# A change to a kernel

A Trainium2 kernel in raw Bass. Each change is traced through the code before it is run; then its result is given, and at the end why.

## The inputs

The reference program's inputs, by name, type and shape:

~~~text
L0_attn_x: float32 [4, 512, 256]
L0_attn_Wx: float32 [512, 256]
L0_attn_Wz: float32 [512, 256]
L0_attn_WB: float32 [8192, 256]
L0_attn_WC: float32 [8192, 256]
L0_attn_Wdt: float32 [64, 256]
L0_attn_Wlam: float32 [64, 256]
L0_attn_Wth: float32 [4096, 256]
L0_attn_A_log: float32 [64]
L0_attn_Bn_w: float32 [128]
L0_attn_Cn_w: float32 [128]
L0_attn_B_bias: float32 [64, 128]
L0_attn_C_bias: float32 [64, 128]
L0_attn_Wout: float32 [256, 512]
L0_ffn_Wr: float32 [64, 256]
L0_ffn_Wg: float32 [64, 256, 96]
L0_ffn_Wu: float32 [64, 256, 96]
L0_ffn_Wd: float32 [64, 96, 256]
~~~

## The kernel

This version passes the check below. Parts that the changes do not touch are left out, as marked.

~~~python
from contextlib import ExitStack
import numpy as np
import concourse.bass as bass
from concourse import mybir
F32 = mybir.dt.float32
F32R = mybir.dt.float32r
ALU = mybir.AluOpType
ACT = mybir.ActivationFunctionType
AX_X = mybir.AxisListType.X
P = 128
BATCH, SEQ, D = 4, 512, 256
KD = D // P
NE, NI, TOPK = 64, 96, 8
GE = 4
GT = GE * NI // P
NG = NE // GE
GW = 3 * GT * D
PIECE = GW // GT
NT = NG * GT
TT = SEQ // P
LAG = 2
NH, HP, NS = 64, 8, 128
NP = NH // 2
CL = 64
NC = SEQ // CL
DIN = NH * HP
KI = DIN // P
UN = 4
PW = 2 * HP
ROWW = 2 * SEQ + NC
BCW, THW = 4 * KD * P, KD * P
EPS_LN, EPS_NORM = 1e-5, 1e-6
MAGIC = 12582912.0
TWO_PI = 6.283185
class Event:
    unit = 1
    def __init__(self, all_events, ctx, nc, name, ahead=0):
        self.sem, self.ahead = ctx.enter_context(nc.semaphore(name)), 1 + ahead
        all_events.append(self)
    def give_ahead(self, eng):
        eng.sem_inc(self.sem, self.ahead)
    def wait(self, eng, count):
        if isinstance(count, int) and count + self.ahead <= 1:
            return
        eng.wait_ge(self.sem, count * self.unit + self.ahead)
    def hold(self, eng, count):
        self.wait(eng, count)
        eng.nop(nofuse=True)
    def mark(self, ins):
        ins.then_inc(self.sem, self.unit)
class Arrival(Event):
    unit = 16
def split_matmul(e, dst, pairs, start, stop):
    n, c, ins = len(pairs) * 3, 0, None
    for (ah, al), (mh, ml) in pairs:
        for a, m in ((ah, mh), (al, mh), (ah, ml)):
            ins = e.matmul(dst, a, m, start=start and c == 0, stop=stop and c == n - 1,
                           skip_group_check=not (start and stop))
            c += 1
    return ins
def build(nc, x_in, w_ffn, w_router, w_bc, w_th, w_x, w_z, w_dtl, w_dth, a_log, w_out, bias_in, norm_w_in,
          sel_ffn_in, ident_in, cst_in, out):
    with ExitStack() as ctx:
        events = []
        def ev(name, ahead=0):
            return Event(events, ctx, nc, name, ahead)
        def arr(name):
            return Arrival(events, ctx, nc, name)
        def sb_in(c):
            return lambda name, shape, dt=F32: c.enter_context(nc.sbuf_tensor(name, shape, dt))
        bank = [ctx.enter_context(nc.psum_tensor(f"bank{i}", [P, SEQ], F32)) for i in range(8)]
        sb = sb_in(ctx)
        xT = sb("xT", [P, KD, SEQ])
        xn = sb("xn", [P, KD, SEQ + 2])
        xh, xl = sb("xh", [P, KD, SEQ], F32R), sb("xl", [P, KD, SEQ], F32R)
        xc, sq = sb("xc", [P, KD, SEQ]), sb("sq", [P, KD, SEQ])
        std, rstd = sb("std", [P, TT]), sb("rstd", [P, TT])
        eps_ln, eps_nm, magic, half_pi = (sb(n, [P, 1]) for n in ("eps_ln", "eps_nm", "magic", "half_pi"))
        mean_w = sb("mean_w", [P, P])
        zero_w = sb("zero_w", [P, P], F32R)
        ident = sb("ident", [P, P])
        wr_sb = sb("wr_sb", [P, KD, NE])
        CST = {}
# ... lines 84 to 88 left out
        cst = sb("cst", [P, at_col])
        constant = lambda n: cst[:, CST[n][0]:CST[n][0] + CST[n][1]]
        row_sel = sb("row_sel", [P, P], F32R)
        one_hot = sb("one_hot", [P, P + 6], F32R)
# ... lines 93 to 95 left out
            sel_raw = sb("sel_raw", [2 * GE, GT, P])
            lmax, wsum, wrec = sb("lmax", [P, TT]), sb("wsum", [P, TT]), sb("wrec", [P, TT])
            lg, ex, rest, wsel, comb = (sb(n, [P, TT, NE]) for n in ("lg", "ex", "rest", "wsel", "comb"))
            top = sb("top", [P, TT, TOPK])
            comb_h, comb_l = sb("comb_h", [NE, SEQ], F32R), sb("comb_l", [NE, SEQ], F32R)
            comb_rows = [sb(f"comb_rows{i}", [2 * GE, SEQ], F32R) for i in range(2)]
            w_raw = [sb(f"w_raw{i}", [P, GW]) for i in range(2)]
            w_hi = [sb(f"w_hi{i}", [P, GW], F32R) for i in range(2)]
            w_lo = [sb(f"w_lo{i}", [P, GW], F32R) for i in range(2)]
            sg, h1, hf = ([sb(f"{n}{i}", [P, SEQ]) for i in range(2)] for n in ("sg", "h1_", "hf"))
            h_hi = [sb(f"h_hi{i}", [P, SEQ], F32R) for i in range(3)]
            h_lo = [sb(f"h_lo{i}", [P, SEQ], F32R) for i in range(3)]
        comb_dram = nc.dram_tensor("comb_dram", [NE, 2, SEQ], F32R, kind="Internal").ap().bitcast(F32)
        attn_ctx = ctx
        sb = sb_in(attn_ctx)
        xbc = [sb(f"xbc{i}", [P, 4, SEQ]) for i in range(4)]
        rot = [sb(f"rot{i}", [P, 4, SEQ]) for i in range(2)]
        tmp = sb("tmp", [P, 4, SEQ])
        sn, cs = ([sb(f"{n}{i}", [P, SEQ]) for i in range(2)] for n in ("sn", "cs"))
        ths, turns, nfr = (sb(n, [P, SEQ]) for n in ("ths", "turns", "nfr"))
        sqt = sb("sqt", [P, 2, SEQ])
        sqs = sb("sqs", [P, 2, SEQ])
        sq_hi, sq_lo = sb("sq_hi", [P, 2, SEQ], F32R), sb("sq_lo", [P, 2, SEQ], F32R)
        btr = sb("btr", [P, 2, SEQ])
        x1, x2 = sb("x1", [P, NH, TT, HP]), sb("x2", [P, NH, TT, HP])
# ... lines 121 to 140 left out
        rc_in, rc, rc_hi, rc_lo = sb("rc_in", [P, 32]), sb("rc", [P, 32]), sb("rc_hi", [P, 32], F32R), sb("rc_lo", [P, 32], F32R)
        dks = [xc[:, i, :] for i in range(2)]
        m1, m2 = sq[:, 0, :], sq[:, 1, :]
        one, cum = sb("one", [P, 1]), sb("cum", [P, SEQ])
# ... lines 145 to 162 left out
        row_dram = nc.dram_tensor("row_dram", [NP, 4, ROWW], F32R, kind="Internal").ap().bitcast(F32)
        rr_dram = [nc.dram_tensor(f"rr_dram{i}", [2, 8, SEQ], F32R, kind="Internal").ap().bitcast(F32) for i in range(2)]
        a_const, a_x, a_out = arr("a_const"), arr("a_x"), arr("a_out")
        a_wraw = [arr(f"a_wraw{i}") for i in range(2)]
        a_combw, a_comb = arr("a_combw"), [arr(f"a_comb{i}") for i in range(2)]
        e_init, e_phase = ev("e_init"), ev("e_phase")
        e_mean, e_xc, e_sq, e_var, e_std, e_rstd, e_xn, e_xh, e_xl = (
            ev(n) for n in "e_mean e_xc e_sq e_var e_std e_rstd e_xn e_xh e_xl".split())
        e_lg, e_sub, e_ex, e_chain, e_comb, e_ct, e_ch, e_cl = (
            ev(n) for n in "e_lg e_sub e_ex e_chain e_comb e_ct e_ch e_cl".split())
        e_hz = ev("e_hz")
        e_g, e_u, e_cb, e_down = ev("e_g"), ev("e_u"), ev("e_cb", 2 * GT), ev("e_down")
        e_silu, e_h1, e_h = ev("e_silu", 2), ev("e_h1", 2), ev("e_h", 2)
        e_hh, e_hl = ev("e_hh", LAG), ev("e_hl", LAG)
        e_wA, e_wP = ev("e_wA"), ev("e_wP")
        PHASES = 3
        def end_phase(e, n):
            e_phase.mark(e.drain())
            e_phase.hold(e, 5 * (n + 1))
        def ln_pe(e, r):
            for k in range(KD):
                ins = e.matmul(bank[2][:, :], mean_w[:, :], xT[:, k, :], start=k == 0, stop=k == KD - 1)
            e_mean.mark(ins)
            e_sq.wait(e, r + 1)
            for t in range(TT):
                for k in range(KD):
                    ins = e.matmul(bank[3][:, t:t + 1], sq[:, k, t * P:(t + 1) * P], mean_w[:, 0:1], start=k == 0, stop=k == KD - 1)
            e_var.mark(ins)
            e_rstd.wait(e, r + 1)
            for t in range(TT):
                ins = e.matmul(bank[2][:, t * P:(t + 1) * P], rstd[:, t:t + 1].to_broadcast([P, P]), ident[:, :], start=True, stop=True)
            e_rb.mark(ins)
        e_rb = ev("e_rb")
        def ln_dve(e, r, between):
            e_mean.wait(e, r + 1)
            for k in range(KD):
                ins = e.tensor_tensor(xc[:, k, :], xT[:, k, :], bank[2][:, :], ALU.subtract)
            e_xc.mark(ins)
            between()
            e_std.wait(e, r + 1)
            e_rstd.mark(e.reciprocal(rstd[:, :], std[:, :]))
            e_rb.wait(e, r + 1)
            for k in range(KD):
                e_xn.mark(e.tensor_tensor(xn[:, k, 0:SEQ], xc[:, k, :], bank[2][:, :], ALU.mult))
            for k in range(KD):
                e_xh.wait(e, KD * r + k + 1)
                e_xl.mark(e.tensor_tensor(xl[:, k, :], xn[:, k, 0:SEQ], xh[:, k, :].bitcast(F32), ALU.subtract))
        def ln_act(e, r, between):
            e_xc.wait(e, r + 1)
            e_sq.mark(e.activation(sq[:, :, :], xc[:, :, :], ACT.Square))
            e_var.wait(e, r + 1)
            e_std.mark(e.activation(std[:, :], bank[3][:, 0:TT], ACT.Sqrt, bias=eps_ln[:, 0:1]))
            between()
            for k in range(KD):
                e_xn.wait(e, KD * r + k + 1)
                e_xh.mark(e.activation(xh[:, k, :], xn[:, k, 0:SEQ], ACT.Copy))
        lgb, ctb = bank[6], bank[7]
        def router_pe(e, f, r):
            e_xn.wait(e, KD * (r + 1))
            for t in range(TT):
                for k in range(KD):
                    ins = e.matmul(lgb[:, t * NE:(t + 1) * NE], xn[:, k, t * P:(t + 1) * P], wr_sb[:, k, :],
                                   start=k == 0, stop=k == KD - 1)
            e_lg.mark(ins)
        def comb_pe(e, f):
            e_comb.hold(e, f + 1)
            for t in range(TT):
                ins = e.transpose(ctb[0:NE, t * P:(t + 1) * P], comb[:, t, :], ident[:, :])
            e_ct.mark(ins)
        CHAIN = 9
        def router_dve(e, f):
            n = [0]
            def step(ins):
                e_chain.mark(ins)
                n[0] += 1
                e_chain.hold(e, f * CHAIN + n[0])
            logits = lgb[:, 0:TT * NE].rearrange("p (t n) -> p t n", t=TT)
            wide = lambda a: a[:, :].unsqueeze(2).to_broadcast([P, TT, NE])
            e_lg.wait(e, f + 1)
            step(e.tensor_reduce(lmax[:, :], logits, AX_X, ALU.max))
            e_sub.mark(e.tensor_tensor(lg[:, :, :], logits, wide(lmax), ALU.subtract))
            e_ex.hold(e, f + 1)
            for t in range(TT):
                ins = e.max(top[:, t, :], ex[:, t, :])
            step(ins)
            for t in range(TT):
                step(e.match_replace(rest[:, t, :], top[:, t, :], ex[:, t, :], -1.0))
            step(e.scalar_tensor_tensor(wsel[:, :, :], rest[:, :, :], 0.0, ex[:, :, :], ALU.is_lt, ALU.mult))
            step(e.tensor_reduce(wsum[:, :], wsel[:, :, :], AX_X, ALU.add))
            step(e.reciprocal(wrec[:, :], wsum[:, :]))
            assert n[0] == CHAIN
            e_comb.mark(e.tensor_tensor(comb[:, :, :], wsel[:, :, :], wide(wrec), ALU.mult))
        def comb_dve(e, f):
            e_ch.wait(e, f + 1)
            e_cl.mark(e.tensor_tensor(comb_l[:, :], ctb[0:NE, :], comb_h[:, :].bitcast(F32), ALU.subtract))
        def router_act(e, f):
            e_sub.wait(e, f + 1)
            e_ex.mark(e.activation(ex[:, :, :], lg[:, :, :], ACT.Exp))
        def comb_act(e, f):
            e_ct.wait(e, f + 1)
            e_ch.mark(e.activation(comb_h[:, :], ctb[0:NE, :], ACT.Copy))
        def router_sp(e, f):
            e_ch.hold(e, f + 1)
            a_combw.mark(e.dma_start(comb_dram[:, 0, :], comb_h[:, :].bitcast(F32)))
            e_cl.hold(e, f + 1)
            a_combw.mark(e.dma_start(comb_dram[:, 1, :], comb_l[:, :].bitcast(F32)))
            a_combw.hold(e, 2 * (f + 1))
        DOWNS = NT + LAG
        SPLITS = NG * GT
# ... lines 272 to 275 left out
        def each_group(e, f, body):
            for g in range(2):
                body(g, f * NG + g, 0, True, False)
            with e.Fori(1, NG // 2 - 1) as it:
                for g in range(2):
                    body(g, f * NG + it * 2 + g, it, False, False)
            for g in range(2):
                body(g, f * NG + NG - 2 + g, NG // 2 - 1, False, True)
        def ffn_pe(e, f):
            e_hz.wait(e, f + 1)
            for m in range(KD):
                e.matmul(bank[m][:, :], zero_w[:, :], xh[:, 0, :], start=True, stop=False, skip_group_check=True)
            def down(i):
                for m in range(KD):
                    ins = split_matmul(e, bank[m][:, :],
                                       [((wd(w_hi[i // GT], i % GT, m), wd(w_lo[i // GT], i % GT, m)),
                                         (h_hi[i % 3][:, :], h_lo[i % 3][:, :]))], False, False)
                e_down.mark(ins)
            def group(g, G, it, first, last):
                def gate_up(i):
                    T = G * GT + i
                    s = (g * GT + i) % 2
                    e_silu.wait(e, T + 1 - 2)
                    e_g.mark(split_matmul(e, bank[2 + s][:, :],
                                          [((wg(w_hi[g], k, i), wg(w_lo[g], k, i)), (xh[:, k, :], xl[:, k, :]))
                                           for k in range(KD)], True, True))
                    e_h1.wait(e, T + 1 - 2)
                    e_u.mark(split_matmul(e, bank[4 + s][:, :],
                                          [((wu(w_hi[g], k, i), wu(w_lo[g], k, i)), (xh[:, k, :], xl[:, k, :]))
                                           for k in range(KD)], True, True))
                for i in range(GT):
                    T = G * GT + i
                    s = (g * GT + i) % 2
                    if i == 0:
                        e_wP.wait(e, GT * G + 2)
                    if i == LAG:
                        e_wP.wait(e, GT * G + 3)
                    if first and g == 0:
                        if i == 0:
                            gate_up(0)
                            gate_up(1)
                            comb_pe(e, f)
                            for n in range(LAG):
                                down(2 * GT - LAG + n)
                        if i == 2:
                            gate_up(2)
                    else:
                        gate_up(i)
                    if i == 0:
                        a_comb[g].wait(e, f * (NG // 2) + it + 1)
                    e_h.wait(e, T + 1 - 2)
                    e_cb.mark(e.matmul(bank[6 + s][:, :], sel[:, i, :], comb_rows[g][:, :], start=True, stop=True))
                    if not (first and g == 0 and i < LAG):
                        e_hl.wait(e, T + 1 - LAG)
                        down((g * GT + i - LAG) % (2 * GT))
            each_group(e, f, group)
            for j in range(LAG):
                e_hl.wait(e, (f + 1) * NT - LAG + j + 1)
                down(2 * GT - LAG + j)
        def ffn_start_act(e, f):
            a_wraw[0].wait(e, f * (NG // 2) + 1)
            for i in range(GT):
                e_wA.mark(e.activation(piece(w_hi[0], i), piece(w_raw[0], i), ACT.Copy))
        def ffn_act(e, f):
            def silu(T, s):
                e_g.wait(e, T + 1)
                e_h1.wait(e, T + 1 - 2)
                e_silu.mark(e.activation(sg[s][:, :], bank[2 + s][:, :], ACT.Silu))
            def group(g, G, it, first, last):
                for i in range(GT):
                    T = G * GT + i
                    s = (g * GT + i) % 2
                    tau = (it * 2 + g) * GT + i
                    if first and g == 0 and i < 2:
                        if i == 0:
                            silu(T, 0)
                            silu(T + 1, 1)
                            comb_act(e, f)
                    else:
                        silu(T, s)
                    e_h.wait(e, T + 1)
                    e_down.wait(e, f * DOWNS + tau)
                    e_hh.mark(e.activation(h_hi[(g * GT + i) % 3][:, :], hf[s][:, :], ACT.Copy))
                    if last and g:
                        continue
                    nx = 1 - g
                    a_wraw[nx].wait(e, f * (NG // 2) + it + 1 + g)
                    if i < 2:
                        e_u.wait(e, GT * G)
                    else:
                        e_down.wait(e, f * DOWNS + (it * 2 + g) * GT + LAG)
                    e_wA.mark(e.activation(piece(w_hi[nx], i), piece(w_raw[nx], i), ACT.Copy))
            each_group(e, f, group)
        def ffn_pool(e, f):
            def lo(s, i):
                e_wP.mark(e.tensor_tensor(piece(w_lo[s], i), piece(w_raw[s], i), piece(w_hi[s], i).bitcast(F32), ALU.subtract))
            for i in range(GT):
                e_wA.wait(e, f * SPLITS + i + 1)
                lo(0, i)
            def group(g, G, it, first, last):
                if not (last and g):
                    for i in range(GT):
                        e_wA.wait(e, GT * (G + 1) + i + 1)
                        lo(1 - g, i)
            each_group(e, f, group)
        def ffn_start_dve(e, f):
            for m in range(KD):
                for i in range(GT - LAG, GT):
                    e.memset(wd(w_hi[1], i, m).bitcast(F32), 0.0)
                    e.memset(wd(w_lo[1], i, m).bitcast(F32), 0.0)
            for sl in range(3 - LAG, 3):
                e.memset(h_hi[sl][:, :].bitcast(F32), 0.0)
                ins = e.memset(h_lo[sl][:, :].bitcast(F32), 0.0)
            e_hz.mark(ins)
        def ffn_dve(e, f):
            def group(g, G, it, first, last):
                for i in range(GT):
                    T = G * GT + i
                    s = (g * GT + i) % 2
                    e_silu.wait(e, T + 1)
                    e_u.wait(e, T + 1)
                    e_h1.mark(e.tensor_tensor(h1[s][:, :], sg[s][:, :], bank[4 + s][:, :], ALU.mult))
                    if first and g == 0 and i == 0:
                        comb_dve(e, f)
                    e_cb.wait(e, T + 1)
                    e_h1.wait(e, T + 1)
                    e_h.mark(e.tensor_tensor(hf[s][:, :], h1[s][:, :], bank[6 + s][:, :], ALU.mult))
                    e_hh.wait(e, T + 1)
                    e_hl.mark(e.tensor_tensor(h_lo[(g * GT + i) % 3][:, :], hf[s][:, :],
                                              h_hi[(g * GT + i) % 3][:, :].bitcast(F32), ALU.subtract))
            each_group(e, f, group)
            e_down.wait(e, (f + 1) * DOWNS)
            for m in range(KD):
                e.scalar_tensor_tensor(xT[:, m, :], bank[m][:, :], 0.5, xT[:, m, :], ALU.mult, ALU.add)
        def ffn_load_sp(e, f):
            for g in range(2):
                a_wraw[g].mark(e.dma_start(w_raw[g][:, :], w_ffn[g]))
        def ffn_sp(e, f):
            def group(g, G, it, first, last):
                e_cb.wait(e, GT * (G - 1))
                n = it * 2 + g
                src = comb_dram[n * GE:(n + 1) * GE] if last else comb_dram[bass.ds(n * GE, GE), :, :]
                a_comb[g].mark(e.dma_start(comb_rows[g][:, :].bitcast(F32), src.rearrange("n h t -> (n h) t")))
                if not last:
                    e_wP.wait(e, GT * (G + 1))
                    a_wraw[g].mark(e.dma_start(w_raw[g][:, :], w_ffn[bass.ds(n + 2, 1), :, :].rearrange("a p c -> (a p) c")))
            each_group(e, f, group)
        a_r1, a_r2, a_roww = arr("a_r1"), arr("a_r2"), arr("a_roww")
# ... lines 424 to 436 left out
        W = [bank[4], bank[5], bank[6], bank[7]]
        XBANK = [bank[0], bank[1]]
        SSB, YB = bank[2], bank[3]
        pair_w = lambda w, i, k: w[:, (i * KD + k) * P:(i * KD + k + 1) * P]
        xpair = [(xh[:, k, :], xl[:, k, :]) for k in range(KD)]
        y4 = lambda a: a.rearrange("p (k h d) -> p k h d", k=NC, h=2 * UN)
        xbanks = [bank[3], W[3], W[0], W[1]]
        def prep_pe(e, b):
            def inner(t):
                for k in range(KD):
                    ins = e.matmul(xbanks[t][:, :], xn[:, k, t * P:(t + 1) * P], wx_sb[:, k, :], start=k == 0, stop=k == KD - 1)
                e_p2.mark(ins)
# ... lines 449 to 507 left out
        PREP_STEPS = 10
# ... lines 509 to 516 left out
            def step(ins):
                e_pd.mark(ins)
                n[0] += 1
                e_pd.wait(e, b * PREP_STEPS + n[0])
# ... lines 521 to 565 left out
        def attn_load_sp(e, b):
            for s in range(2):
                a_th[s].mark(e.dma_start(th_raw[s][:, :], w_th[s]))
                a_wb[s].mark(e.dma_start(wb_raw[s][:, :], w_bc[s]))
            for dst, src in ((wx_sb, w_x), (wdtl_sb, w_dtl), (wdth_sb, w_dth),
                             (bias, bias_in), (norm_w, norm_w_in), (neg_a, a_log)):
                a_aw.mark(e.dma_start(dst[:], src))
        def early_sp(e, b):
            e_tP.hold(e, b * NP + 1)
            a_th[0].mark(e.dma_start(th_raw[0][:, :], w_th[2]))
            for i in range(2):
                e_bP.hold(e, b * NP + 1 + i)
                a_wb[i].mark(e.dma_start(wb_raw[i][:, :], w_bc[2 + i]))
        def attn_start_act(e, b):
            st_act(e, b * NP, 0, b * (NP // 2) + 1)
            sb_act(e, b * NP, 0, b * (NP // 2) + 1)
            sb_act(e, b * NP + 1, 1, b * (NP // 2) + 1)
# ... lines 583 to 597 left out
        def T_pe(e, m, j):
            e_tP.wait(e, m + 1)
            e_bt.wait(e, 2 * (m - 2))
            e_th.mark(split_matmul(e, W[2][:, :], [((pair_w(th_hi[j % 2], 0, k), pair_w(th_lo[j % 2], 0, k)), xpair[k])
                                                   for k in range(KD)], True, True))
            e_H.wait(e, m - 2)
            r = slice(32 * (j % 4), 32 * (j % 4) + 4)
            e_dtb.mark(e.matmul(W[3][:, :], row_sel[r, :], rows[r, 0:SEQ], start=True, stop=True))
        def T_dve1(e, m, j):
            e_ths.wait(e, m + 1)
            e_dtb.wait(e, m + 1)
            e_nfr.wait(e, m)
            e_tu.mark(e.tensor_tensor(turns[:, :], ths[:, :], W[3][:, :], ALU.mult))
            e_tu.wait(e, m + 1)
            e_cum.mark(e.tensor_tensor_scan(cum[:, :], ones, turns[:, :], 0.0, ALU.mult, ALU.add))
        def T_dve2(e, m, j):
            e_rnd.wait(e, m + 1)
            e_cs.wait(e, m)
            e_cum.wait(e, m + 1)
            e_nfr.mark(e.scalar_tensor_tensor(nfr[:, :], rnd[:, :], MAGIC, cum[:, :], ALU.subtract, ALU.subtract))
        def T_act1(e, m, j):
            e_th.wait(e, m + 1)
            e_tu.wait(e, m)
            e_cs.wait(e, m)
            e_ths.mark(e.activation(ths[:, :], W[2][:, :], ACT.Copy, scale=float(1 / (2 * np.pi))))
        def T_act2(e, m, j):
            e_cum.wait(e, m + 1)
            e_nfr.wait(e, m)
            e_rnd.mark(e.activation(rnd[:, :], cum[:, :], ACT.Identity, bias=magic[:, 0:1]))
        def T_act3(e, m, j):
            e_nfr.wait(e, m + 1)
            e_t.wait(e, 2 * (m - 1))
            e_afr.mark(e.activation(afr[:, :], nfr[:, :], ACT.Abs))
            e.activation(sn[j % 2][:, :], nfr[:, :], ACT.Sin, scale=-TWO_PI)
            e_afr.wait(e, m + 1)
            e_cs.mark(e.activation(cs[j % 2][:, :], afr[:, :], ACT.Sin, scale=-TWO_PI, bias=half_pi[:, 0:1]))
        def A_pe(e, m, j, parts=range(4)):
            if parts[0] == 0:
                e_bP.wait(e, m + 1)
            for i in parts:
                e_X.wait(e, 4 * m + i - 1)
                e_pj.mark(split_matmul(e, XBANK[i % 2][:, :],
                                       [((pair_w(wb_hi[j % 2], i, k), pair_w(wb_lo[j % 2], i, k)), xpair[k])
                                        for k in range(KD)], True, True))
        def ss_pe(e, m, j):
            if j % 2 == 0:
                e_sr.wait(e, m // 2 if isinstance(m, int) else m >> 1)
            for ty in range(2):
                e_sql.wait(e, 2 * m + ty + 1)
                c = (j % 2) * 2 + ty
                for part in (sq_hi, sq_lo):
                    ins = e.matmul(SSB[:, :], one_hot[:, 6 - 2 * c:6 - 2 * c + P], part[:, ty, :],
                                   start=c == 0 and part is sq_hi, stop=c == 3 and part is sq_lo, skip_group_check=True)
                e_ssm.mark(ins)
        def A_act(e, m, j, parts=range(4)):
            if parts[0] == 0:
                e_t.wait(e, 2 * (m - 3))
            for i in parts:
                e_pj.wait(e, 4 * m + i + 1)
                e.activation(xbc[j % 4][:, i, :], XBANK[i % 2][:, :], ACT.Copy)
                if i % 2 == 0:
                    e_sqs.wait(e, 2 * m + i // 2)
                e_X.mark(e.activation(sqt[:, i % 2, :], XBANK[i % 2][:, :], ACT.Square))
        def A_pool(e, m, types=range(2)):
            for ty in types:
                e_X.wait(e, 4 * m + 2 * ty + 2)
                e_sql.wait(e, 2 * (m - 1) + ty + 1)
                e_sqs.mark(e.tensor_tensor(sqs[:, ty, :], sqt[:, 0, :], sqt[:, 1, :], ALU.add))
        def sq_act(e, m, types=range(2)):
            for ty in types:
                e_sqs.wait(e, 2 * m + ty + 1)
                e_ssm.wait(e, 2 * (m - 1) + ty + 1)
                e_sqh.mark(e.activation(sq_hi[:, ty, :], sqs[:, ty, :], ACT.Copy))
        def sq_pool(e, m, types=range(2)):
            for ty in types:
                e_sqh.wait(e, 2 * m + ty + 1)
                e_sql.mark(e.tensor_tensor(sq_lo[:, ty, :], sqs[:, ty, :], sq_hi[:, ty, :].bitcast(F32), ALU.subtract))
        e_sqh, e_sql = ev("e_sqh"), ev("e_sql", 2)
        def split_act(e, s, m, evA, free, arrival, raw, hi, n):
            arrival[s].wait(e, n)
            free()
            evA.mark(e.activation(hi[s][:, :], raw[s][:, :], ACT.Copy))
        def sb_act(e, m, j, cnt):
            a_wb[j % 2].wait(e, cnt)
            e_pj.wait(e, 4 * (m - 1))
            e_bA.mark(e.activation(wb_hi[j % 2][:, :], wb_raw[j % 2][:, :], ACT.Copy))
        def sb_pool(e, m, j):
            e_bA.wait(e, m + 1)
            e_bP.mark(e.tensor_tensor(wb_lo[j % 2][:, :], wb_raw[j % 2][:, :], wb_hi[j % 2][:, :].bitcast(F32), ALU.subtract))
        def st_act(e, m, j, cnt):
            a_th[j % 2].wait(e, cnt)
            e_th.wait(e, m - 1)
            e_tA.mark(e.activation(th_hi[j % 2][:, :], th_raw[j % 2][:, :], ACT.Copy))
        def st_pool(e, m, j):
            e_tA.wait(e, m + 1)
            e_tP.mark(e.tensor_tensor(th_lo[j % 2][:, :], th_raw[j % 2][:, :], th_hi[j % 2][:, :].bitcast(F32), ALU.subtract))
        def R_act(e, gm):
            e_ssm.wait(e, 4 * (gm + 1))
            a_r1.wait(e, gm)
            e_sr.mark(e.activation(stdr[:, :], SSB[0:8, :], ACT.Sqrt, scale=1.0 / NS, bias=eps_nm[0:8, 0:1]))
        def R_dve(e, gm):
            a_r1.wait(e, gm + 1)
            a_r2.wait(e, 2 * gm)
            e_rc.mark(e.reciprocal(rc[:, :], rc_in[:, :]))
            e_rc.wait(e, 2 * gm + 1)
            e_rc.mark(e.tensor_copy(rc_hi[:, :], rc[:, :]))
            e_rc.wait(e, 2 * gm + 2)
            e_rl.mark(e.tensor_tensor(rc_lo[:, :], rc[:, :], rc_hi[:, :].bitcast(F32), ALU.subtract))
        e_rc = ev("e_rc")
        def R_sp(e, gm, par, cnt):
            e_sr.hold(e, gm + 1)
            e_rl.hold(e, gm)
            a_r1.mark(e.dma_start(rc_in[:, :], stdr[:, :].rearrange("r (c w) -> r c w", w=32)))
            e_rl.hold(e, gm + 1)
            for hl, src in ((0, rc_hi), (1, rc_lo)):
                dst = rr_dram[par][hl].rearrange("r (c w) -> (r c) w", w=32)
                a_r2.mark(e.dma_start(dst, src[:, :].bitcast(F32)))
            a_r2.hold(e, 2 * (gm + 1))
            e_rC.hold(e, 2 * (gm - 1))
            for a in range(2):
                src = rr_dram[par].rearrange("h (g a) t -> a h g t", a=2)[a]
                a_rr[par].mark(e.dma_start(rrow[32 * par + 2 * a:32 * par + 2 * a + 2, :, :].bitcast(F32), src))
        def F_pe(e, n, j, cnt):
            par = (j // 2) % 2
            if j % 2 == 0:
                a_rr[par].wait(e, 2 * cnt)
            e_M.wait(e, n - 1)
            r = slice(32 * par, 32 * par + 4)
            for ty, evt in ((0, e_rB), (1, e_rC)):
                evt.mark(e.matmul(W[ty][:, :], row_sel[r, :], rrow[r, (j % 2) * 2 + ty, :], start=True, stop=True))
        def F_pe2(e, n, j, with_T):
            e_ths.wait(e, n + 2 if with_T else n + 1)
            r = slice(32 * j, 32 * j + 4)
            e_aB.mark(e.matmul(W[2][:, :], row_sel[r, :], rows[r, SEQ:2 * SEQ], start=True, stop=True))
        def F_dve1(e, n, j):
            e_X.wait(e, 4 * (n + 1))
            for ty, src, dst in ((0, e_rB, e_xb), (1, e_rC, e_xcc)):
                src.wait(e, n + 1)
                for i in (2 * ty, 2 * ty + 1):
                    ins = e.scalar_tensor_tensor(xbc[j][:, i, :], xbc[j][:, i, :], norm_w[:, i:i + 1], W[ty][:, :], ALU.mult, ALU.mult)
                dst.mark(ins)
        def F_dve2(e, n, j):
            p2, dk = j % 2, dks[j % 2]
            e_aB.wait(e, n + 1)
            e_M.wait(e, n - 1)
            e_D.mark(e.tensor_tensor_scan(dk, constant("shift_mask"), W[2][:, :], 0.0, ALU.add, ALU.mult))
            e_D.wait(e, n + 1)
            e_xp.wait(e, n + 1)
            e_S.wait(e, n - 1)
            dend = dk.rearrange("p (c w) -> p c w", w=CL)[:, :, CL - 1:CL].to_broadcast([P, 2 * TT, PW])
            e_xw.mark(e.scalar_tensor_tensor(xwp[p2][:, :].rearrange("p (c w) -> p c w", w=PW), dend, constant("last_row"),
                                             x1p[j][:, :].rearrange("p (c w) -> p c w", w=PW), ALU.add, ALU.mult))
# ... lines 750 to 762 left out
        def F_pool(e, n, j, types):
            R = rot[j % 2]
            for ty in types:
                e_t.wait(e, 2 * n + ty + 1)
                e.tensor_tensor(R[:, 2 * ty, :], R[:, 2 * ty, :], tmp[:, 2 * ty, :], ALU.subtract)
                ins = e.tensor_tensor(R[:, 2 * ty + 1, :], R[:, 2 * ty + 1, :], tmp[:, 2 * ty + 1, :], ALU.add)
            if ty == 1:
                e_R.mark(ins)
        def XP_pool(e, n, j, q):
            e_Y.wait(e, n - 3)
            mask = constant("chunk_mask").rearrange("p (c k d) -> p c k d", c=2 * TT, k=2)
            for dst, src in ((x1p, x1), (x2p, x2)):
                v = src[:, bass.ds(2 * q, 2) if not isinstance(q, int) else slice(2 * q, 2 * q + 2), :, :]
                v = v.rearrange("p a t d -> p (a t) d").unsqueeze(2).to_broadcast([P, 2 * TT, 2, HP])
                ins = e.tensor_tensor(dst[j % 4][:, :].rearrange("p (c k d) -> p c k d", c=2 * TT, k=2), v, mask, ALU.mult)
            e_xp.mark(ins)
        def K1_pe(e, p, j, with_F, with_T):
            R = rot[j % 2]
# ... lines 781 to 798 left out
        def K_act(e, p, j):
            for eo in range(2):
                e_bte.wait(e, 2 * p + eo + 1)
                e_S.wait(e, p)
                e_bt.mark(e.activation(btr[:, eo, :], W[1 + eo][:, :], ACT.Copy))
        def K_dve1(e, p, j):
            e_G.wait(e, p + 1)
            e_D.wait(e, p + 1)
            e_Y.wait(e, p)
            half, dk = slice(0, SEQ // 2), dks[j % 2]
            for a in range(2):
                g, c = W[3 if a == 0 else 0][:, half], slice(a * SEQ // 2, (a + 1) * SEQ // 2)
                e.tensor_tensor(m1[:, c], g, dk[:, c], ALU.mult)
                ins = e.tensor_tensor(m2[:, c], g, constant("diag_mask")[:, c], ALU.mult)
            e_M.mark(ins)
        def K2_pe(e, p, j):
# ... lines 815 to 818 left out
            S = W[3]
# ... lines 820 to 828 left out
        def K_dve2(e, p, j):
            e_S.wait(e, p + 1)
            e_Y.wait(e, p)
            v = lambda a: a.rearrange("p (c k) -> p c k", k=NC)[:, :, 1:NC]
            e_sm.mark(e.tensor_tensor(v(st_in[:, :]), v(W[3][:, 0:256]),
                                      constant("head_mask").rearrange("p (c k) -> p c k", k=NC - 1), ALU.mult))
            e_sm.wait(e, p + 1)
            e_H.mark(e.tensor_tensor_scan(st[:, :], W[3][:, 256:512], st_in[:, :], 0.0, ALU.mult, ALU.add))
        def Y_pe(e, p, j, yev):
# ... lines 838 to 840 left out
            c16 = slice(PW * j, PW * j + PW)
            c4 = lambda a: a.rearrange("p (c k d) -> p c k d", k=2, d=HP)
            for a in range(2):
                for t in range(TT):
# ... lines 845 to 853 left out
        def Y_dve(e, p, q4, n):
# ... lines 855 to 857 left out
            else:
                dec, cols = decay_t[CL:P, :, bass.ds(q4, UN), :], bass.ds(q4 * PW, UN * PW)
            dec = dec.rearrange("p k q a -> p k (q a)").unsqueeze(3).to_broadcast([CL, NC, 2 * UN, HP])
            e_ym.mark(e.tensor_tensor(y4(ytmp), y4(YB[CL:P, :]), dec, ALU.mult))
            e_ym.wait(e, n + 1)
            for h in range(2):
                of = lambda a: a.rearrange("p (t h w) -> p t h w", t=TT, h=2)[:, :, h, :]
                ins = e.tensor_tensor(ysb[h * CL:(h + 1) * CL, :, cols], of(ytmp), of(YB[0:CL, :]), ALU.add)
            e_yev.mark(ins)
        e_ym = ev("e_ym")
        def turn(eng, e, b, it, first, last):
            N, Q = b * NP + it * UN, it * UN
            NB = NP // UN
            for j in range(UN):
                n, q, p = N + j, Q + j, N + j - 1
                jp = (j - 1) % UN
                T = not (last and j == UN - 1)
                A = not last or j == 0
                SS = not last or j <= 1
                RG = j % 2 == 1 and not (last and j == 3)
                K = not (first and j == 0)
                gm = b * (NP // 2) + it * 2 + j // 2
                if eng == "pe":
                    if first and j == 1:
                        e_D.wait(e, n)
                    if T:
                        a_rows[(j + 1) % 4].wait(e, b * NB + it + 1 + (j == 3))
                        T_pe(e, n + 1, j + 1)
                    F_pe(e, n, j, b * NB + it + 1)
                    if A:
                        A_pe(e, n + 3, j + 3, [0])
                    F_pe2(e, n, j, T)
                    if A:
                        A_pe(e, n + 3, j + 3, [1])
                    if SS:
                        ss_pe(e, n + 2, j)
                    if K:
                        K1_pe(e, p, jp, True, T)
                    if A:
                        A_pe(e, n + 3, j + 3, [2])
                    if K:
                        K2_pe(e, p, jp)
                    if A:
                        A_pe(e, n + 3, j + 3, [3])
                    if K:
                        Y_pe(e, p, jp, b * NB + it)
                elif eng == "act":
                    if T:
# ... lines 906 to 908 left out
                    if not (last and j >= 2):
                        st_act(e, n + 2, j, b * (NP // 2) + it * 2 + 2 + j // 2)
                    if A:
                        A_act(e, n + 3, j + 3, [0])
                    if not last:
                        sb_act(e, n + 4, j, b * (NP // 2) + it * 2 + 3 + j // 2)
                    if T:
                        T_act2(e, n + 1, j + 1)
# ... lines 917 to 964 left out
                elif eng == "sp":
                    if not (last and j >= 2):
                        e_S.hold(e, n - 1)
                        s = (j + 2) % 4
                        src = row_dram[q + 2] if isinstance(q, int) else row_dram[bass.ds(q + 2, 1)].rearrange("a r w -> (a r) w")
                        a_rows[s].mark(e.dma_start(rows[32 * s:32 * s + 4, :].bitcast(F32), src))
                    if not (last and j >= 1):
                        e_tP.hold(e, n + 2)
                        src = w_th[q + 3] if isinstance(q, int) else w_th[bass.ds(q + 3, 1)].rearrange("a p w -> (a p) w")
                        a_th[(j + 1) % 2].mark(e.dma_start(th_raw[(j + 1) % 2][:, :], src))
                    if not last:
                        e_bP.hold(e, n + 3)
                        src = w_bc[q + 4] if isinstance(q, int) else w_bc[bass.ds(q + 4, 1)].rearrange("a p w -> (a p) w")
                        a_wb[j % 2].mark(e.dma_start(wb_raw[j % 2][:, :], src))
                    if RG:
                        R_sp(e, gm + 1, (j // 2 + 1) % 2, b * NB + it + 1)
        def pairs(eng, e, b):
            N, NB = b * NP, NP // UN
            G = b * (NP // 2)
            if eng == "pe":
                e_p3.wait(e, 3 * b + 3)
                e_x12.wait(e, b + 1)
                a_rows[0].wait(e, b * NB + 1)
                T_pe(e, N, 0)
                e_tu.wait(e, N + 1)
            elif eng == "act":
                R_act(e, G)
                st_act(e, N + 1, 1, G + 1)
                A_act(e, N + 2, 2)
                sb_act(e, N + 3, 1, G + 2)
                T_act1(e, N, 0)
                T_act2(e, N, 0)
                T_act3(e, N, 0)
                sq_act(e, N + 2, [0])
            elif eng == "pool":
                st_pool(e, N, 0)
                sb_pool(e, N, 0)
                sb_pool(e, N + 1, 1)
                A_pool(e, N)
                sb_pool(e, N + 2, 0)
                sq_pool(e, N)
                A_pool(e, N + 1)
                sq_pool(e, N + 1)
                e_x12.wait(e, b + 1)
                XP_pool(e, N, 0, 0)
                st_pool(e, N + 1, 1)
                A_pool(e, N + 2)
                sb_pool(e, N + 3, 1)
                sq_pool(e, N + 2, [0])
            elif eng == "dve":
                T_dve1(e, N, 0)
                T_dve2(e, N, 0)
                R_dve(e, G)
            elif eng == "sp":
                R_sp(e, G, 0, b * NB + 1)
            turn(eng, e, b, 0, True, False)
            with e.Fori(1, NB - 1) as it:
                turn(eng, e, b, it, False, False)
            turn(eng, e, b, NB - 1, False, True)
            if eng == "sp":
                e_t.hold(e, 2 * (N + NP - 3))
                a_tw.mark(e.dma_start(wz_sb, w_z))
                a_tw.mark(e.dma_start(wo_sb, w_out))
            p, j = N + NP - 1, UN - 1
            if eng == "pe":
                K1_pe(e, p, j, False, False)
                K2_pe(e, p, j)
                Y_pe(e, p, j, 0)
            elif eng == "act":
                K_act(e, p, j)
            elif eng == "dve":
                K_dve1(e, p, j)
                K_dve2(e, p, j)
                Y_dve(e, p, NP - UN, b * NB + NB - 1)
        def tail_pe(e, b):
            a_tw.wait(e, 2 * (b + 1))
            for f in range(KI):
                for k in range(KD):
                    ins = e.matmul(bank[4 + f][:, :], wz_sb[:, k, f * P:(f + 1) * P], xn[:, k, 0:SEQ], start=k == 0, stop=k == KD - 1)
                e_z.mark(ins)
            e_yev.wait(e, (b + 1) * (NP // UN))
            for f in range(KI):
                for t in range(TT):
                    ins = e.transpose(bank[f][:, t * P:(t + 1) * P], ysb[:, t, f * P:(f + 1) * P], ident[:, :])
                e_yT.mark(ins)
            e_gt.wait(e, KI * (b + 1))
            for m in range(KD):
                for f in range(KI):
                    ins = e.matmul(bank[4 + m][:, :], wo_sb[:, f, m * P:(m + 1) * P], gated[:, f, :], start=f == 0, stop=f == KI - 1)
                e_o.mark(ins)
        def tail_act(e, b):
            e_Y.wait(e, (b + 1) * NP)
            for f in range(KI):
                e_z.wait(e, KI * b + f + 1)
                e_sz.mark(e.activation(silu_z[:, f, :], bank[4 + f][:, :], ACT.Silu))
        def tail_dve(e, b):
            for f in range(KI):
                e_sz.wait(e, KI * b + f + 1)
                e_yT.wait(e, KI * b + f + 1)
                e_gt.mark(e.tensor_tensor(gated[:, f, :], silu_z[:, f, :], bank[f][:, :], ALU.mult))
            for m in range(KD):
                e_o.wait(e, KD * b + m + 1)
                e.tensor_tensor(xT[:, m, :], xT[:, m, :], bank[4 + m][:, :], ALU.add)
        NCONST = 4
        block = ctx.enter_context(nc.Block())
        def give_ahead(e, n):
            for v in events[n::5]:
                v.give_ahead(e)
        @block.tensor
        def _(e):
            give_ahead(e, 0)
            a_const.wait(e, NCONST)
            e_init.wait(e, 3)
            with e.Fori(0, BATCH) as b:
                a_x.wait(e, b + 1)
                ln_pe(e, 3 * b)
                router_pe(e, 2 * b, 3 * b)
                e_xl.wait(e, KD * (3 * b + 1))
                ffn_pe(e, 2 * b)
                end_phase(e, PHASES * b)
                ln_pe(e, 3 * b + 1)
                e_xn.wait(e, KD * (3 * b + 2))
                prep_pe(e, b)
                pairs("pe", e, b)
                tail_pe(e, b)
                end_phase(e, PHASES * b + 1)
                ln_pe(e, 3 * b + 2)
                router_pe(e, 2 * b + 1, 3 * b + 2)
                e_xl.wait(e, KD * (3 * b + 3))
                ffn_pe(e, 2 * b + 1)
                end_phase(e, PHASES * b + 2)
        @block.scalar
        def _(e):
            give_ahead(e, 1)
            a_const.wait(e, NCONST)
            e.activation(sel[:, :, :], sel_raw[:, :, :], ACT.Copy)
            e.activation(one_hot[:, :], constant("one_hot"), ACT.Copy)
            e_init.mark(e.activation(row_sel[:, :], constant("row_sel"), ACT.Copy))
            e_init.wait(e, 3)
            with e.Fori(0, BATCH) as b:
                ln_act(e, 3 * b, lambda: ffn_start_act(e, 2 * b))
                router_act(e, 2 * b)
                ffn_act(e, 2 * b)
                end_phase(e, PHASES * b)
                ln_act(e, 3 * b + 1, lambda: attn_start_act(e, b))
                prep_act(e, b)
                pairs("act", e, b)
                tail_act(e, b)
                end_phase(e, PHASES * b + 1)
                ln_act(e, 3 * b + 2, lambda: ffn_start_act(e, 2 * b + 1))
                router_act(e, 2 * b + 1)
                ffn_act(e, 2 * b + 1)
                end_phase(e, PHASES * b + 2)
        @block.gpsimd
        def _(e):
            give_ahead(e, 2)
            e.memset(zero_w[:, :].bitcast(F32), 0.0)
            e.memset(mean_w[:, :], 1.0 / D)
            e.memset(xn[:, :, SEQ:], 0.0)
            e.memset(eps_nm[:, :], EPS_NORM)
            e.memset(magic[:, :], MAGIC)
            e.memset(half_pi[:, :], float(np.pi / 2))
            e_init.mark(e.memset(eps_ln[:, :], EPS_LN))
            with e.Fori(0, BATCH) as b:
                ffn_pool(e, 2 * b)
                end_phase(e, PHASES * b)
                pairs("pool", e, b)
                end_phase(e, PHASES * b + 1)
                ffn_pool(e, 2 * b + 1)
                end_phase(e, PHASES * b + 2)
        @block.vector
        def _(e):
            give_ahead(e, 3)
            e_init.mark(e.memset(top[:, :, :], 0.0))
            with e.Fori(0, BATCH) as b:
                ln_dve(e, 3 * b, lambda: ffn_start_dve(e, 2 * b))
                router_dve(e, 2 * b)
                ffn_dve(e, 2 * b)
                end_phase(e, PHASES * b)
                ln_dve(e, 3 * b + 1, lambda: None)
                a_aw.wait(e, 6 * (b + 1))
                prep_dve(e, b)
                pairs("dve", e, b)
                tail_dve(e, b)
                end_phase(e, PHASES * b + 1)
                ln_dve(e, 3 * b + 2, lambda: ffn_start_dve(e, 2 * b + 1))
                router_dve(e, 2 * b + 1)
                ffn_dve(e, 2 * b + 1)
                end_phase(e, PHASES * b + 2)
        @block.sync
        def _(e):
            give_ahead(e, 4)
            a_const.mark(e.dma_start(sel_raw[:, :, :], sel_ffn_in))
            a_const.mark(e.dma_start(ident[:, :], ident_in))
            a_const.mark(e.dma_start(wr_sb[:, :, :], w_router))
            a_const.mark(e.dma_start(cst[:, :], cst_in))
            e_init.wait(e, 3)
            with e.Fori(0, BATCH) as b:
                a_out.wait(e, b)
                a_x.mark(e.dma_start(xT[:, :, :], x_in[bass.ds(b, 1), :, :, :].rearrange("a p k t -> (a p) k t")))
                ffn_load_sp(e, 2 * b)
                router_sp(e, 2 * b)
                ffn_sp(e, 2 * b)
                end_phase(e, PHASES * b)
                attn_load_sp(e, b)
                early_sp(e, b)
                prep_sp(e, b)
                pairs("sp", e, b)
                end_phase(e, PHASES * b + 1)
                ffn_load_sp(e, 2 * b + 1)
                router_sp(e, 2 * b + 1)
                ffn_sp(e, 2 * b + 1)
                end_phase(e, PHASES * b + 2)
                a_out.mark(e.dma_start(out[bass.ds(b, 1), :, :, :].rearrange("a p k t -> (a p) k t"), xT[:, :, :]))
            a_out.wait(e, BATCH)
def feature_major(w):
    return np.ascontiguousarray(w.reshape(-1, P, w.shape[1]).transpose(1, 0, 2))
def arrays_of(a):
    x = a["L0_attn_x"].transpose(0, 2, 1).reshape(BATCH, KD, P, SEQ).transpose(0, 2, 1, 3)
    groups = []
    for n in range(NG):
        s = slice(n * GE, (n + 1) * GE)
        g, u = (a[w][s].transpose(1, 0, 2).reshape(KD, P, GT * P).transpose(1, 0, 2).reshape(P, -1)
                for w in ("L0_ffn_Wg", "L0_ffn_Wu"))
        d = a["L0_ffn_Wd"][s].reshape(GT, P, D).transpose(1, 0, 2).reshape(P, -1)
        groups.append(np.concatenate([g, u, d], axis=1))
    def tiles(w, eo):
        w = w.reshape(NP, 2, -1, eo, D).transpose(0, 3, 4, 1, 2).reshape(NP, eo, KD, P, P)
        return w.transpose(0, 3, 1, 2, 4)
    bc = np.concatenate([tiles(a["L0_attn_WB"], 2), tiles(a["L0_attn_WC"], 2)], axis=2).reshape(NP, P, BCW)
    th = tiles(a["L0_attn_Wth"], 1).reshape(NP, P, THW)
    per_row = lambda v: v.reshape(NP, 2, NS // 2, 2).transpose(1, 2, 0, 3).reshape(P, NP, 2)
    bias = np.concatenate([per_row(a["L0_attn_B_bias"]), per_row(a["L0_attn_C_bias"])], axis=2)
    nw = np.concatenate([np.tile(a[w].reshape(NS // 2, 2), (2, 1)) for w in ("L0_attn_Bn_w", "L0_attn_Cn_w")], axis=1)
    by_parity = lambda v: v.reshape(NP, 2, -1).transpose(1, 0, 2).reshape(NH, -1)
    sel = np.zeros((2 * GE, GT, P), np.float32)
    for i in range(GT):
# ... lines 1202 to 1215 left out
    arrays = {
        "x_in": x,
        "w_ffn": np.stack(groups),
        "w_router": feature_major(a["L0_ffn_Wr"].T),
# ... lines 1220 to 1234 left out
def kernel(**inputs):
    import concourse.bacc as bacc
    from concourse.bass_utils import run_bass_kernel_spmd
    arrays = arrays_of({k: np.asarray(v) for k, v in inputs.items()})
    nc = bacc.Bacc("TRN2", target_bir_lowering=False, num_devices=1)
    args = [nc.dram_tensor(n, v.shape, mybir.dt.from_np(v.dtype), kind="ExternalInput").ap() for n, v in arrays.items()]
    out = nc.dram_tensor("out_x", (BATCH, P, KD, SEQ), F32, kind="ExternalOutput").ap()
    build(nc, *args, out)
    r = run_bass_kernel_spmd(nc, [arrays], core_ids=[0])
    got = r.results[0]["out_x"]
    return np.ascontiguousarray(got.transpose(0, 3, 2, 1).reshape(BATCH, SEQ, D))
~~~

## The check

Each version is built for the chip and then run in the instruction-level simulator with its race detector on. The run must end, and the outputs must be finite and agree with the reference within bounds. A version can fail by a data race, a semaphore race, a deadlock, NaN or inf, wrong values, a read of memory that it has not written, or a refusal by the build. The simulator fills memory that was never written with NaN and refuses most reads of bytes that still belong to an earlier tile.

## Change 1, to the kernel above

~~~diff
--- before.py
+++ after.py
@@ -105,6 +105,8 @@
             sg, h1, hf = ([sb(f"{n}{i}", [P, SEQ]) for i in range(2)] for n in ("sg", "h1_", "hf"))
             h_hi = [sb(f"h_hi{i}", [P, SEQ], F32R) for i in range(3)]
             h_lo = [sb(f"h_lo{i}", [P, SEQ], F32R) for i in range(3)]
+            x_first = sb("x_first", [P, KD, SEQ])
+            x_last = sb("x_last", [P, KD, SEQ])
         comb_dram = nc.dram_tensor("comb_dram", [NE, 2, SEQ], F32R, kind="Internal").ap().bitcast(F32)
         attn_ctx = ctx
         sb = sb_in(attn_ctx)
@@ -179,9 +181,9 @@
         def end_phase(e, n):
             e_phase.mark(e.drain())
             e_phase.hold(e, 5 * (n + 1))
-        def ln_pe(e, r):
+        def ln_pe(e, r, x=xT):
             for k in range(KD):
-                ins = e.matmul(bank[2][:, :], mean_w[:, :], xT[:, k, :], start=k == 0, stop=k == KD - 1)
+                ins = e.matmul(bank[2][:, :], mean_w[:, :], x[:, k, :], start=k == 0, stop=k == KD - 1)
             e_mean.mark(ins)
             e_sq.wait(e, r + 1)
             for t in range(TT):
@@ -193,10 +195,10 @@
                 ins = e.matmul(bank[2][:, t * P:(t + 1) * P], rstd[:, t:t + 1].to_broadcast([P, P]), ident[:, :], start=True, stop=True)
             e_rb.mark(ins)
         e_rb = ev("e_rb")
-        def ln_dve(e, r, between):
+        def ln_dve(e, r, between, x=xT):
             e_mean.wait(e, r + 1)
             for k in range(KD):
-                ins = e.tensor_tensor(xc[:, k, :], xT[:, k, :], bank[2][:, :], ALU.subtract)
+                ins = e.tensor_tensor(xc[:, k, :], x[:, k, :], bank[2][:, :], ALU.subtract)
             e_xc.mark(ins)
             between()
             e_std.wait(e, r + 1)
@@ -387,7 +389,7 @@
                 e.memset(h_hi[sl][:, :].bitcast(F32), 0.0)
                 ins = e.memset(h_lo[sl][:, :].bitcast(F32), 0.0)
             e_hz.mark(ins)
-        def ffn_dve(e, f):
+        def ffn_dve(e, f, x_from, x_to):
             def group(g, G, it, first, last):
                 for i in range(GT):
                     T = G * GT + i
@@ -406,7 +408,7 @@
             each_group(e, f, group)
             e_down.wait(e, (f + 1) * DOWNS)
             for m in range(KD):
-                e.scalar_tensor_tensor(xT[:, m, :], bank[m][:, :], 0.5, xT[:, m, :], ALU.mult, ALU.add)
+                e.scalar_tensor_tensor(x_to[:, m, :], bank[m][:, :], 0.5, x_from[:, m, :], ALU.mult, ALU.add)
         def ffn_load_sp(e, f):
             for g in range(2):
                 a_wraw[g].mark(e.dma_start(w_raw[g][:, :], w_ffn[g]))
@@ -883,9 +885,9 @@
                     if T:
                         a_rows[(j + 1) % 4].wait(e, b * NB + it + 1 + (j == 3))
                         T_pe(e, n + 1, j + 1)
-                    F_pe(e, n, j, b * NB + it + 1)
                     if A:
                         A_pe(e, n + 3, j + 3, [0])
+                    F_pe(e, n, j, b * NB + it + 1)
                     F_pe2(e, n, j, T)
                     if A:
                         A_pe(e, n + 3, j + 3, [1])
@@ -1012,9 +1014,9 @@
                 sb_pool(e, N + 3, 1)
                 sq_pool(e, N + 2, [0])
             elif eng == "dve":
+                R_dve(e, G)
                 T_dve1(e, N, 0)
                 T_dve2(e, N, 0)
-                R_dve(e, G)
             elif eng == "sp":
                 R_sp(e, G, 0, b * NB + 1)
             turn(eng, e, b, 0, True, False)
@@ -1077,7 +1079,7 @@
             e_init.wait(e, 3)
             with e.Fori(0, BATCH) as b:
                 a_x.wait(e, b + 1)
-                ln_pe(e, 3 * b)
+                ln_pe(e, 3 * b, x_first)
                 router_pe(e, 2 * b, 3 * b)
                 e_xl.wait(e, KD * (3 * b + 1))
                 ffn_pe(e, 2 * b)
@@ -1137,9 +1139,9 @@
             give_ahead(e, 3)
             e_init.mark(e.memset(top[:, :, :], 0.0))
             with e.Fori(0, BATCH) as b:
-                ln_dve(e, 3 * b, lambda: ffn_start_dve(e, 2 * b))
+                ln_dve(e, 3 * b, lambda: ffn_start_dve(e, 2 * b), x_first)
                 router_dve(e, 2 * b)
-                ffn_dve(e, 2 * b)
+                ffn_dve(e, 2 * b, x_first, xT)
                 end_phase(e, PHASES * b)
                 ln_dve(e, 3 * b + 1, lambda: None)
                 a_aw.wait(e, 6 * (b + 1))
@@ -1149,22 +1151,22 @@
                 end_phase(e, PHASES * b + 1)
                 ln_dve(e, 3 * b + 2, lambda: ffn_start_dve(e, 2 * b + 1))
                 router_dve(e, 2 * b + 1)
-                ffn_dve(e, 2 * b + 1)
+                ffn_dve(e, 2 * b + 1, xT, x_last)
                 end_phase(e, PHASES * b + 2)
         @block.sync
         def _(e):
             give_ahead(e, 4)
+            a_x.mark(e.dma_start(x_first[:, :, :], x_in[0]))
             a_const.mark(e.dma_start(sel_raw[:, :, :], sel_ffn_in))
             a_const.mark(e.dma_start(ident[:, :], ident_in))
             a_const.mark(e.dma_start(wr_sb[:, :, :], w_router))
             a_const.mark(e.dma_start(cst[:, :], cst_in))
             e_init.wait(e, 3)
             with e.Fori(0, BATCH) as b:
-                a_out.wait(e, b)
-                a_x.mark(e.dma_start(xT[:, :, :], x_in[bass.ds(b, 1), :, :, :].rearrange("a p k t -> (a p) k t")))
                 ffn_load_sp(e, 2 * b)
                 router_sp(e, 2 * b)
                 ffn_sp(e, 2 * b)
+                a_out.hold(e, b)
                 end_phase(e, PHASES * b)
                 attn_load_sp(e, b)
                 early_sp(e, b)
@@ -1172,10 +1174,12 @@
                 pairs("sp", e, b)
                 end_phase(e, PHASES * b + 1)
                 ffn_load_sp(e, 2 * b + 1)
+                a_x.mark(e.dma_start(x_first[:, :, :], x_in[bass.ds((b + 1) % BATCH, 1), :, :, :].rearrange("a p k t -> (a p) k t")))
                 router_sp(e, 2 * b + 1)
                 ffn_sp(e, 2 * b + 1)
                 end_phase(e, PHASES * b + 2)
-                a_out.mark(e.dma_start(out[bass.ds(b, 1), :, :, :].rearrange("a p k t -> (a p) k t"), xT[:, :, :]))
+                a_out.mark(e.dma_start(out[bass.ds(b, 1), :, :, :].rearrange("a p k t -> (a p) k t"), x_last[:, :, :]))
+            a_x.hold(e, BATCH + 1)
             a_out.wait(e, BATCH)
 def feature_major(w):
     return np.ascontiguousarray(w.reshape(-1, P, w.shape[1]).transpose(1, 0, 2))
~~~

### Trace

1. The diff, hunk by hunk.
- `x_first` and `x_last` are added at the end of the indented FFN block, each [P, 2, 512] F32, 4096 bytes per partition.
- `ln_pe` and `ln_dve` gain `x=xT`; they touch bank[2] and xc.
- `ffn_dve` gains `x_from`, `x_to` for the final residual from bank[0] and bank[1].
- In `turn`, PE issues `A_pe(n+3,…,[0])` before `F_pe(n)`: bank[0] against W[0], W[1].
- In `pairs`, DVE runs `R_dve(e, G)` before `T_dve1` and `T_dve2`.
- The batch loop passes `x_first` to phase 0, writes xT there, and writes `x_last` in phase 2.
- SP loads x_first once before the loop (`a_x`), then again at the head of each phase 2 with index `(b + 1) % BATCH`.
- `a_out.hold(e, b)` moves to the end of SP's phase 0. The store reads x_last. `a_x.hold(e, BATCH + 1)` follows the loop.

2. Lifetime of the new buffers. The FFN block is indented and `attn_ctx = ctx` follows it, so the printed structure points to a scope that closes. The opening lines 93 to 95 are left out. Attention buffers may then cover x_first and x_last. Do live values cross an attention phase?
The FFN sizes are: sel_raw 1536, the three small tiles 48, five [TT, NE] tiles 5120, top 128, comb_h/l 4096, comb_rows 4096, weights 55296, sg/h1/hf 12288, h_hi/lo 12288. That is 94,896 bytes.
The attention list reaches 92,160 after btr; x1 ends at 100,352 and x2 at 108,544. By this packing x_first (about 94,900 to 99,000) lies in x1, and x_last straddles x1 and x2. The aliasing has to be tested in time.

3. Space. The FFN side becomes 103,088 bytes, while the visible attention list alone is 108,544 through x2. With overlaid scopes the larger side does not grow. The full total cannot be formed because declarations are left out.

4. x_first in time. Load 0 is issued before the loop, when no attention instruction has run. PE reads it in `ln_pe(e, 3 * b, x_first)` after `a_x.wait(e, b + 1)`. At b=0 the threshold is 1·16+1 = 17: the one ahead unit plus a full DMA.
DVE reads it after `e_mean.wait`, which PE marks after that wait, and again in `ffn_dve` of phase 0. Attention starts after `end_phase(e, PHASES * b)`, for which all five engines drain and mark. The next load is issued by SP after `end_phase(e, PHASES * b + 1)`, so x1's users have drained. It fills x_first during phase 2, where nothing reads it, and PE of batch b+1 waits for it, at batch 1 for 33. Neither write after read nor aliasing remains open.

5. a_x counts. There is one load before the loop and four inside: 5·16+1 = 81. The final `a_x.hold(e, BATCH + 1)` waits for 81. Can two loads share the semaphore in flight, the danger the Trainium skill's DMA page gives for shared DMA semaphores? Load b+1 is issued after phase 1 of batch b, and PE passed its wait for load b in phase 0 of that batch. Only one is in flight.
The first load is issued possibly before another engine's `give_ahead` of a_x. A threshold of 17 still needs both contributions, as with `a_const.wait(e, NCONST)` at 65.

6. Index. `(b + 1) % BATCH` gives 1, 2, 3, 0. The last trip reloads batch 0, unused and in bounds. `x_in[0]` is [P, KD, SEQ], matching x_first. Whether the builder lowers a modulo on the loop value is not shown in the printed lines; the expression is a power-of-two remainder and no printed rule forbids it.

7. x_last in time. DVE writes it in phase 2, all engines pass `end_phase(e, PHASES * b + 2)`, and SP issues the store. The store may still be reading during phase 0 of batch b+1. Could attention overwrite x1 or x2 under it?
SP executes `a_out.hold(e, b)` before its phase 0 mark: b=0 needs 1, b=1 needs 17, b=3 needs 49. No engine enters attention before SP marks, so the store has landed. Phase 0 itself does not write x_last. The last store is caught by `a_out.wait(e, BATCH)` at 65. The old wait at the loop head protected xT from reload; xT now has no DMA.

8. Residual values. Phase 0 computes xT = 0.5·bank + x_first, where the input previously sat in xT. Attention normalises xT by default, and `tail_dve` adds into xT. Phase 2 reads xT and writes x_last, which goes out. xT is fully written (both m) before its first read in each batch, with a barrier between. `scalar_tensor_tensor` still has one PSUM tensor and one SBUF tensor.

9. Do the next batch's phase 0 writes to xT collide with anything? The final xT readers are `ffn_dve` on DVE and the earlier `ln_pe`, `ln_dve`, all drained at `end_phase(e, PHASES * b + 2)`.

10. PE swap, memory. `A_pe` part 0 writes XBANK[0] = bank[0] after `e_X.wait(e, 4 * m - 1)`, which covers ACT's reading of part 2 of m−1, the last use of that bank. `F_pe` writes bank[4] and bank[5] after `e_M.wait(e, n - 1)`. Each keeps its own waits, and `T_pe` and `F_pe2` touch W[2], W[3].

11. PE swap, progress. `F_pe(n)` now stands behind e_bP ≥ n+4 and e_X ≥ 4n+11 (ahead units apart). For n=0: `sb_pool(e, N + 3, 1)` and `A_act(e, N + 2, 2)` sit in the preamble and need no `F_pe(0)`.
For a middle trip n=5: e_X 31 is part 2 of A_act(7), turn 4; it needs e_t 8, from pair 3, and sums from Pool. wb for pair 8 is loaded in SP's turn 4 after `e_bP.hold(e, n + 3)`, that is 7. An earlier `R_sp` needs e_rC only for older pairs: turn 3 gives gm+1 = 2, hence 2 marks, F_pe(1).
In the last turn only j=0 has A; for n=28 the weights of pair 31 come from turn 27. No printed chain reaches back to `F_pe(n)`. Lines 917 to 964 (Pool and DVE order) are left out.

12. DVE swap. `R_dve(G)` waits a_r1, from `R_sp(G)`, from `R_act(G)`. ACT runs R_act before `T_act1(N)`, so T_dve1 already stood behind R_act through e_ths. Only SP's path is new: it reaches `R_sp` after prep_sp (left out), holds e_rl for gm, and sends rc_in. The second `e_rl.hold(gm + 1)` is served by R_dve itself. PE's `e_tu.wait(e, N + 1)` merely comes later, and e_ssm for pairs N and N+1 must come from the earlier, partly unseen prep_pe, since `turn` starts at `ss_pe(n + 2)`. No circle closes.

13. DVE data hazards. R_dve uses rc_in, rc, rc_hi, rc_lo with e_rc waits between dependent steps. T_dve2's nfr is now the last preamble write; `T_dve1` of the next pair waits `e_nfr`, and ACT waits e_nfr too.

14. Weighing. No fault follows from the printed lines. The riskiest access is the store from x_last, whose bytes attention may reuse; `a_out.hold(e, b)` before SP's phase 0 mark closes it. Remaining doubt lies in the modulo index and in the omitted Pool and DVE order. The forecast is that the version passes.

Verdict before the run: it passes the check (chance of passing: 84 in 100).

### Result

The version passed the check.

## Why change 1 passed

A near version deadlocked:

~~~text
DeadlockException: Deadlock detected!
simulate(): machine quiescent with 29 timeline(s) still parked — deadlock:
  core 0 I-3555: parked on SemWait { wait: SyncWait { sync_type: semaphore, id: 111, ant_name: Some("e_xc"), wait_mode: sem_ge_reg, wait_value: None, wait_reg: Some("Activation_tmp_3552") }, receive_overhead_ns: 8 }
  core 0 I-5563: parked on SemWait { wait: SyncWait { sync_type: semaphore, id: 137, ant_name: Some("e_wA"), wait_mode: sem_ge_reg, wait_value: None, wait_reg: Some("Pool_tmp_5560") }, receive_overhead_ns: 35 }
[cut]
~~~

From that version to this one:

~~~diff
--- before.py
+++ after.py
@@ -1157,4 +1157,5 @@
         def _(e):
             give_ahead(e, 4)
+            a_x.mark(e.dma_start(x_first[:, :, :], x_in[0]))
             a_const.mark(e.dma_start(sel_raw[:, :, :], sel_ffn_in))
             a_const.mark(e.dma_start(ident[:, :], ident_in))
~~~

The change takes the input load out of the head of each batch and prefetches it. The loads inside the loop now come in the second FFN phase and fetch batch `(b + 1) % BATCH`, so nothing inside the loop loads batch 0 in time. The added `a_x.mark(e.dma_start(x_first[:, :, :], x_in[0]))` before SP's loop does.

At b=0, PE stands at `a_x.wait(e, b + 1)`, which needs 1·16+1 = 17: one unit given ahead plus one full DMA.

The near version lacks only that line. There `a_x` stays at 1, and SP cannot reach the first load in the loop. `router_sp` holds on `e_ch`, and PE's mark in `end_phase` never comes.

The message fits. PE never marks `e_mean`, so `ln_dve` never marks `e_xc`, and I-3555 (register `Activation_tmp_3552`) parks on `e_xc`. `ffn_start_act` runs after `e_var` in `ln_act`, so `e_wA` is never marked and Pool's I-5563 parks there.

The wait for the missing load follows from the code; the message shows its victims, and PE's own line is not among those printed. With the line, five loads also satisfy `a_x.hold(e, BATCH + 1)` at 5·16+1 = 81.

On a chip. No chip run of this version is shown, and a pass in the simulator leaves that open.

The trace in hindsight. Steps 4 and 5 decided it: the load before the loop, 17 for batch 0, 33 for batch 1, 81 at the end. They did not follow what its absence would do. Step 14 ranked the `x_last` store as the riskiest access instead; `a_out.hold(e, b)` does close that one.

The byte sums 94,896, 103,088 and 108,544, the thresholds 1, 17, 49 and 65, and the `e_X` and `e_bP` counts of step 11 recount correctly.

Steps 2 and 3 rest partly on unseen scope lines, step 11 on the omitted Pool and DVE order, and step 12 on `prep_sp` and `prep_pe`. The pass settles, for the checker, the modulo index, the space and both reorderings.

To carry over. When a loop's load is moved to prefetch the next trip, check that a load before the loop serves trip 0, and recount the semaphore for the first wait and the final hold.
